# A change to a kernel

A Trainium2 kernel in raw Bass. Each change is traced through the code before it is run; then its result is given, and at the end why.

## The inputs

From the reference program:

~~~python
kernel_name = 'mk_decoder_preln_d2_seqx_r8_6b60b1'
~~~

The reference program's inputs, by name, type and shape:

~~~text
x: float32 [8, 256, 128]
ctx_1024: float32 [8, 256, 128]
L0_attn_Wq: float32 [128, 128]
L0_attn_Wk: float32 [128, 8]
L0_attn_Wv: float32 [128, 8]
L0_attn_Wo: float32 [128, 128]
L0_xattn_Wq: float32 [128, 128]
L0_xattn_bq: float32 [128]
L0_xattn_Wk: float32 [128, 128]
L0_xattn_bk: float32 [128]
L0_xattn_Wv: float32 [128, 128]
L0_xattn_bv: float32 [128]
L0_xattn_Wo: float32 [128, 128]
L0_xattn_bo: float32 [128]
L0_ffn_router_w: float32 [8, 128]
L0_ffn_w1: float32 [8, 512, 128]
L0_ffn_b1: float32 [8, 512]
L0_ffn_w2: float32 [8, 128, 512]
L0_ffn_b2: float32 [8, 128]
L1_attn_in_proj_w: float32 [384, 128]
L1_attn_in_proj_b: float32 [384]
L1_attn_out_proj_w: float32 [128, 256]
L1_attn_out_proj_b: float32 [128]
L1_attn_dyn_w: float32 [240, 128]
L1_attn_dyn_b: float32 [240]
L1_xattn_w_q: float32 [128, 128]
L1_xattn_w_kv: float32 [128, 256]
L1_xattn_w_proj: float32 [128, 128]
L1_xattn_w_rel: float32 [1, 16]
L1_ffn_scale: float32 [128]
L1_ffn_centroids: float32 [8, 128]
L1_ffn_up_w: float32 [8, 128, 512]
L1_ffn_down_w: float32 [8, 256, 128]
~~~

## The kernel

This version passes the check below. Parts that the changes do not touch are left out, as marked.

~~~python
from contextlib import ExitStack, contextmanager
import concourse.bass as bass
from concourse import mybir
F32 = mybir.dt.float32
BF16 = mybir.dt.bfloat16
F32R = mybir.dt.float32r
I32 = mybir.dt.int32
ALU = mybir.AluOpType
ACT = mybir.ActivationFunctionType
AX = mybir.AxisListType
P = 128
B, S, D = 8, 256, 128
H, HD = 16, 8
TILES = B * S // P
HALVES = S // P
LN_EPS = 1e-5
RMS_EPS = 1e-6
SCALE = HD ** -0.5
RSQRT_SEED = 1597463007.0
QUAD = 4
NQUAD = H // QUAD
SLOTS = 6
ROWS_QK = SLOTS * HD
ROW_REL = ROWS_QK
ROWS_MAX = 96
ROW_M = 96
ROWS_ALL = 98
VW = HD + 1
VCOLS = H * VW + 32
STACKS = 3
VBUFS = 4
SBANKS = 3
@contextmanager
def phase_semaphores(nc, name):
    taken = []
    def sem(nm):
        taken.append(nc.alloc_semaphore(f"{name}_{nm}"))
        return taken[-1]
    yield sem
    with nc.Block() as block:
        @block.gpsimd
        def _(pool):
            nc.clear_and_free_semaphores(taken)
def newton_rsqrt(eng, done, base, var, gain, eps, y, t):
    k = 0
    def step(ins):
        nonlocal k
        ins.then_inc(done, 1)
        k += 1
        eng.wait_ge(done, base + k)
    step(eng.tensor_scalar(t[0], var, gain, eps, ALU.mult, ALU.add))
    step(eng.tensor_scalar(y.bitcast(I32), t[0].bitcast(I32), -0.5, RSQRT_SEED, ALU.mult, ALU.add))
    for last in (False, True):
        step(eng.tensor_tensor(t[1], y, y, ALU.mult))
# ... lines 55 to 63 left out
NEWTON_STEPS = 12
SCORES_LAG = 6
TICK = (
# ... lines 67 to 69 left out
    (4, "xnt", 2, 0), (5, "read_xnt", 2, 0),
    (6, "qk", 2, 0), (7, "load", 1, 0), (7, "read_qk", 2, 0),
    (7, "pv", -2, 3), (8, "ot", -2, 1),
    (9, "v", 2, 0), (10, "read_v", 2, 0),
# ... lines 74 to 81 left out
    def add(kind, v, k=0):
        if 0 <= v < n:
            out.append((kind, v, k))
# ... lines 85 to 101 left out
def attention_phase(nc, name, x_all, ident, layers, ctxT, scratch, stackQ, stackK, Vp, first_load=None):
    n = B * len(layers)
    with ExitStack() as ctx:
        def sb(nm, shape, dt):
            return ctx.enter_context(nc.sbuf_tensor(f"{name}_{nm}", shape, dt))
        def ps(nm, shape):
            return ctx.enter_context(nc.psum_tensor(f"{name}_{nm}", shape, F32))
# ... lines 109 to 113 left out
        xn = sb("xn", [P, HALVES, D], F32)
# ... lines 115 to 130 left out
        W = []
# ... lines 132 to 155 left out
        s_w = sem("s_w")
# ... lines 157 to 168 left out
        s_xnT = sem("s_xnT")
        s_qk_mm = sem("s_qk_mm")
        s_qk = sem("s_qk")
        s_part = sem("s_part")
        s_parts = sem("s_parts")
        s_spill = sem("s_spill")
# ... lines 175 to 194 left out
        STEPS = attention_steps(n)
        n_w = sum(4 + (4 if i in biased else 0) for i in range(len(layers))) - 4
        def layer(v):
            return layers[v // B]
        def head_of(v, h):
            return 0 if layer(v)["mqa"] else h
        def loaded(v, half):
            shared = sum(layer(u)["mqa"] for u in range(v + 1))
            return 32 * (v + 1) - (16 * shared if half else 0)
        def stats(v):
            return min(v + 1, 2) + max(v - B + 1, 0)
        def stat_tiles(v):
            return {0: (0, HALVES), 1: (HALVES, TILES - HALVES)}.get(v, (HALVES * (v % B), HALVES))
        def misc_of(k):
            return miscB if k == 0 else miscA
        def kvT(v):
            if layer(v)["ctx"]:
                return ctxT[:, (v % B) * S:(v % B + 1) * S]
            return xnT[v % 2][:, :]
        block = ctx.enter_context(nc.Block())
        @block.sync
        def _(sp):
# ... lines 217 to 222 left out
            for lay, w in zip(layers, W):
                for k in ("wq", "wk", "wv", "wo"):
                    sp.dma_start(w[k][:, :], lay[k]).then_inc(s_w0 if w is W[0] else s_w, 16)
                if "bq" in w:
                    for k in ("bq", "bk", "bv"):
                        sp.dma_start(w[k][:, :], lay[k]).then_inc(s_w, 16)
                    sp.dma_start(w["bo"][:, 0, :], lay["bo"].partition_broadcast(P)).then_inc(s_w, 16)
            if first_load:
                sp.dma_start(ctxT[:, :], first_load["ctxT"]).then_inc(s_ctx, 16)
            if rel is not None:
                sp.wait_ge(s_rel, 9)
                for qk, at, src in ((0, 0, relrow[:, 0:3, :]), (1, 3, relrow[:, 0:3, :]),
                                    (0, 3, relrow[:, 4:5, :].to_broadcast([H, 3, S])),
                                    (1, 0, relrow[:, 3:4, :].to_broadcast([H, 3, S]))):
                    sp.dma_start(rel_scratch[qk, at:at + 3].rearrange("c h q -> h c q"), src).then_inc(s_rel_w, 16)
                sp.wait_ge(s_rel_w, 16 * 5)
                for i in range(STACKS):
                    for qk, dst in ((0, stackQ[i]), (1, stackK[i])):
                        sp.dma_start(dst[ROW_REL:ROW_REL + 6, :, :], rel_scratch[qk]).then_inc(s_relrows, 16)
            def load(v):
                if v >= STACKS:
                    sp.wait_ge(s_scores, H * (v - STACKS + 1))
                elif first_load:
                    sp.wait_ge(s_zeros, 2 * (v + 1))
                sp.wait_ge(s_spill, 96 * (v + 1))
                for half in range(2):
                    lo = half * H // 2
                    sp.dma_start(stackQ[v % STACKS][0:ROWS_QK, lo:lo + H // 2, :],
                                 scratch[v % 2, 0].rearrange("s (d h) q -> (s d) h q", h=H)[:, lo:lo + H // 2, :])\
                        .then_inc(s_load[half], 16)
                    if layer(v)["mqa"]:
                        nk = 1 - half
                    else:
                        nk = H // 2
                    if nk:
                        sp.dma_start(stackK[v % STACKS][0:ROWS_QK, lo:lo + nk, :],
                                     scratch[v % 2, 1].rearrange("s (d h) q -> (s d) h q", h=H)[:, lo:lo + nk, :])\
                            .then_inc(s_load[half], 16)
            for kind, v, k in STEPS:
                if kind == "read_qk":
                    sp.wait_ge(s_parts, v + 1)
                    if v >= 2:
                        sp.wait_ge(s_load[0], loaded(v - 2, 0))
                        sp.wait_ge(s_load[1], loaded(v - 2, 1))
                    parts = parts_[v % 2]
                    for qk, groups in ((0, ((0, 1, 3), (1, 1, 2), (2, 1, 1))), (1, ((0, 3, 1), (0, 2, 1), (0, 1, 1)))):
                        slot = 0
                        for part, many, times in groups:
                            src = parts[:, part:part + many, qk, :]
                            if times > 1:
                                src = parts[:, part:part + 1, qk, :].to_broadcast([P, times, S])
                            m = many * times
                            sp.dma_start(scratch[v % 2, qk, slot:slot + m].rearrange("s p q -> p s q"), src)\
                                .then_inc(s_spill, 16)
                            slot += m
                elif kind == "load":
                    load(v)
                elif kind == "read_negm":
                    sp.wait_ge(s_mlo, v + 1)
                    for c in range(2):
                        sp.dma_start(stackQ[v % STACKS][ROW_M + c:ROW_M + c + 1, :, :], mparts[:, c, :])\
                            .then_inc(s_mrows, 16)
        def cut(eng, v):
            qk32, parts = qk32_[v % 2], parts_[v % 2]
            eng.wait_ge(s_qk, v + 1)
            if v >= 1:
                eng.wait_ge(s_parts, v)
            if v >= 2:
                eng.wait_ge(s_spill, 96 * (v - 1))
            eng.tensor_tensor(parts[:, 1, :, :], qk32[:, :, :], parts[:, 0, :, :], ALU.subtract).then_inc(s_part, 1)
            eng.tensor_tensor(r32[:, :, :], qk32[:, :, :], parts[:, 0, :, :], ALU.subtract).then_inc(s_part, 1)
            eng.wait_ge(s_part, 2 * v + 2)
            eng.tensor_tensor(parts[:, 2, :, :], r32[:, :, :], parts[:, 1, :, :], ALU.subtract).then_inc(s_parts, 1)
        @block.gpsimd
        def _(pool):
            if first_load:
                pool.memset(ident[:, :], 0.0).then_inc(s_ident, 1)
                pool.wait_ge(s_ident, 1)
                pool.affine_select(out=ident[:, :], in_=ident[:, :], compare_op=ALU.not_equal, fill=1.0,
                                   base=0, pattern=[[-1, P]], channel_multiplier=1).then_inc(s_ident, 1)
                for t in Vp:
                    pool.memset(t[:, :, :], 1.0).then_inc(s_vones, 1)
            if rel is not None:
                pool.iota(pos[:, :], [[1, S]], base=0, channel_multiplier=0,
                          allow_small_or_imprecise_dtypes=True).then_inc(s_rel, 1)
            b1 = B * biased[0] if biased else 0
            for kind, v, k in STEPS:
                if kind == "stat" and v > 0:
                    lo, m = stat_tiles(v)
                    pool.wait_ge(s_stat, stats(v))
                    if v >= B:
                        pool.wait_ge(s_norm, v - B + 1)
                    newton_rsqrt(pool, s_newton, NEWTON_STEPS * (stats(v) - 1), mv[:, lo:lo + m, 1], 1.0, LN_EPS,
                                 rstd[:, lo:lo + m], [t[:, 0:m] for t in nt])
                elif kind == "read_qk":
                    cut(pool, v)
                    if v // B in biased:
                        xt = x_all[:, 2 * (v % B):2 * (v % B) + 2, :]
                        bo = W[v // B]["bo"][:, :, :].to_broadcast([P, HALVES, D])
                        if v == b1:
                            pool.wait_ge(s_bo, 1)
                        pool.wait_ge(s_norm, v + 1)
                        pool.tensor_tensor(xt, xt, bo, ALU.add).then_inc(s_xbias, 1)
                    if first_load and 1 <= v <= STACKS:
                        pool.wait_ge(s_parts, v + 1)
                        pool.memset(stackK[v - 1][ROW_M:ROWS_ALL, :, :], 1.0).then_inc(s_kones, 1)
                        pool.wait_ge(s_kones, v)
        @block.scalar
        def _(act):
            for kind, v, k in STEPS:
                if kind == "read_xnt":
                    act.wait_ge(s_xnT_mm, v + 1)
                    act.activation(xnT[v % 2][:, :], miscA[:, 0:S], ACT.Copy).then_inc(s_xnT, 1)
                    if v == 0:
                        for i in biased:
                            act.wait_ge(s_w, 16 * n_w)
                            if first_load:
                                act.wait_ge(s_ident, 2)
                            act.activation(W[i]["bvw"][:, :], ident[:, :], ACT.Identity, bias=W[i]["bv"][:, 0:1], scale=0.0)\
                                .then_inc(s_bvw, 1)
                elif kind == "read_qk":
                    act.wait_ge(s_qk_mm, v + 1)
                    qk32, parts = qk32_[v % 2], parts_[v % 2]
                    if v >= 2:
                        act.wait_ge(s_parts, v - 1)
                        act.wait_ge(s_spill, 96 * (v - 1))
                    w = W[v // B]
                    if "bq" in w:
                        if v == B * biased[0]:
                            act.wait_ge(s_w, 16 * n_w)
                        for c, bias in ((0, w["bq"]), (1, w["bk"])):
                            act.activation(qk32[:, c, :], miscB[:, c * S:(c + 1) * S], ACT.Identity, bias=bias[:, 0:1])
                            ins = act.activation(parts[:, 0, c, :], miscB[:, c * S:(c + 1) * S], ACT.Identity, bias=bias[:, 0:1])
                    else:
                        act.activation(qk32[:, :, :].rearrange("p a b -> p (a b)"), miscB[:, :], ACT.Copy)
                        ins = act.activation(parts[:, 0, :, :].rearrange("p a b -> p (a b)"), miscB[:, :], ACT.Copy)
                    ins.then_inc(s_qk, 1)
                elif kind == "read_v":
                    act.wait_ge(s_v_mm, v + 1)
                    if v == 0 and first_load:
                        act.wait_ge(s_vones, VBUFS)
                    if v >= VBUFS:
                        act.wait_ge(s_pv, NQUAD * (v - VBUFS + 1))
                    nh = 1 if layer(v)["mqa"] else H
                    act.activation(
                        Vp[v % VBUFS][:, :, 0:nh * VW].rearrange("p k (h w) -> p k h w", w=VW)[:, :, :, 0:HD],
                        miscB[:, 0:2 * P].rearrange("p (k c) -> p k c", k=2)[:, :, 0:nh * HD].rearrange("p k (h w) -> p k h w", w=HD),
                        ACT.Copy).then_inc(s_v, 1)
                elif kind == "scores":
                    m = H * v + k
                    act.wait_ge(s_scores, m + 1)
                    q = m // QUAD
                    if k % QUAD == 0 and q >= 2:
                        act.wait_ge(s_pv, q - 1)
                    act.activation(prob[q % 2][:, m % QUAD, :, :].rearrange("p b c -> p (b c)"),
                                   scoresP[m % SBANKS][:, :, :].rearrange("p b c -> p (b c)"),
                                   ACT.Exp, scale=SCALE).then_inc(s_exp, 1)
                elif kind == "ot":
                    act.wait_ge(s_pv, NQUAD * v + 2 * k + 2)
                    if v >= 1:
                        act.wait_ge(s_fin_mm, 2 * (v - 1) + k + 1)
                    act.activation(oT[k][:, :, :].rearrange("p a b -> p (a b)"),
                                   outP[:, :, :].rearrange("p a b -> p (a b)"), ACT.Copy).then_inc(s_oT, 1)
                elif kind == "read_ont":
                    act.wait_ge(s_ont_mm, v + 1)
                    if v >= 1:
                        act.wait_ge(s_out_mm, v)
                    act.activation(onT[:, :], miscA[:, 0:S], ACT.Copy).then_inc(s_onT, 1)
        @block.vector
        def _(dve):
            def clear(i):
                if first_load:
                    for t in (stackQ[i], stackK[i]):
                        dve.memset(t[0:ROW_M, :, :].rearrange("p h q -> p (h q)").bitcast(F32), 0.0).then_inc(s_zeros, 1)
# ... lines 397 to 400 left out
                def step(ins):
                    nonlocal k
                    ins.then_inc(s_rel, 1)
                    k += 1
                    dve.wait_ge(s_rel, k)
# ... lines 406 to 484 left out
        def _(pe):
            if first_load:
                pe.wait_ge(s_ident, 2)
            for kind, v, k in STEPS:
                if kind == "xnt":
# ... lines 490 to 492 left out
                    elif v >= 1:
                        pe.wait_ge(s_xnT, v)
                    if v == 1 and biased:
                        w = W[biased[0]]
# ... lines 497 to 502 left out
                elif kind == "qk":
                    pe.wait_ge(s_xnT, v + 1)
                    if v >= 4:
                        pe.wait_ge(s_on, 2 * (v - 4) + 1)
# ... lines 507 to 510 left out
                    if v == B:
                        pe.wait_ge(s_w, 16 * n_w)
                    if first_load and layer(v)["ctx"]:
                        pe.wait_ge(s_ctx, 16)
# ... lines 515 to 517 left out
                elif kind == "v":
                    pe.wait_ge(s_qk, v + 1)
                    nv = HD if layer(v)["mqa"] else D
                    for c in range(HALVES):
# ... lines 522 to 538 left out
                elif kind == "negm":
# ... lines 540 to 542 left out
                    else:
                        pe.wait_ge(s_xnT, min(v + 3, n))
                    for c in range(HALVES):
                        ins = pe.transpose(miscA[0:H, c * P:(c + 1) * P], mx[v % 2][:, c, :], ident[:, :])
# ... lines 547 to 574 left out
                elif kind == "fin":
# ... lines 576 to 581 left out
                    else:
                        pe.wait_ge(s_xnT, min(v + 5, n))
                        pe.wait_ge(s_mlo, min(v + 2, n))
                    for c in range(HALVES):
# ... lines 586 to 602 left out
def attention_buffers(nc):
    with ExitStack() as ctx:
        def sb(nm, shape, dt):
            return ctx.enter_context(nc.sbuf_tensor(nm, shape, dt))
        yield ([sb(f"stackQ{i}", [ROWS_ALL, H, S], BF16) for i in range(STACKS)],
               [sb(f"stackK{i}", [ROWS_ALL, H, S], BF16) for i in range(STACKS)],
               [sb(f"Vp{i}", [P, HALVES, VCOLS], F32) for i in range(VBUFS)])
CHUNKS = 4
CT = TILES // CHUNKS
CN = CT * P
E = 8
# ... lines 614 to 626 left out
        self.s_xnT = sem("s_xnT")
def norm_stats(dve, n, x_all):
    for c in range(CHUNKS):
        for i in range(CT * c, CT * c + CT):
            dve.bn_stats(n.bn[:, i, :], x_all[:, i, :]).then_inc(n.s_bn, 1)
        dve.wait_ge(n.s_bn, CT * (c + 1))
        for i in range(CT * c, CT * c + CT):
            ins = dve.bn_aggr(n.mv[:, i, :], n.bn[:, i, :])
        ins.then_inc(n.s_stat, 1)
FIRST = slice(0, CT)
REST = slice(CT, TILES)
def roots(pool, n, k, var, eps, out):
    newton_rsqrt(pool, n.s_newton, NEWTON_STEPS * k, var, 1.0, eps, out, [t[:, 0:var.shape[1]] for t in n.nt])
def norm_roots(pool, n, k, tiles):
    pool.wait_ge(n.s_stat, tiles.stop // CT)
    roots(pool, n, k, n.mv[:, tiles, 1], LN_EPS, n.rstd[:, tiles])
def norm_turn(pe, n, c, src, ident):
    pe.wait_ge(n.s_norm, c + 1)
    if c >= 2:
        pe.wait_ge(n.s_xnT, c - 1)
    for i in range(CT):
        ins = pe.transpose(n.turnP[c % 2][:, i * P:(i + 1) * P], src(i), ident[:, :])
    ins.then_inc(n.s_turn, 1)
def norm_copy(act, n, c):
    act.wait_ge(n.s_turn, c + 1)
    act.activation(n.xnT[:, c * CN:(c + 1) * CN], n.turnP[c % 2][:, :], ACT.Copy).then_inc(n.s_xnT, 1)
def ffn_phase(nc, name, x_all, ident, gated, experts, router, rms_scale, gate_scratch, out=None):
    n_up = 4
    n_down = 2 if gated else 4
    w_cols = experts.shape[2]
    M_COLS = (n_up + n_down) * P
    with ExitStack() as ctx:
        def sb(nm, shape, dt=F32):
            return ctx.enter_context(nc.sbuf_tensor(f"{name}_{nm}", shape, dt))
        def ps(nm, shape):
            return ctx.enter_context(nc.psum_tensor(f"{name}_{nm}", shape, F32))
# ... lines 663 to 665 left out
        xn = acc[:, :].rearrange("p (t d) -> p t d", d=D)
# ... lines 667 to 673 left out
        first = sb("first", [P, TILES, E])
# ... lines 675 to 677 left out
        at = sb("at", [P, TILES, 1])
# ... lines 679 to 716 left out
        s_spill = sem("s_spill")
# ... lines 718 to 738 left out
        U = 2 * CHUNKS
        PAIRS = E // 2
        def past(i, u, k=0, per_unit=1):
            return i * (U * per_unit) + (u + 2) * per_unit + k + 1
        def rms_roots(pool, g, k, tiles):
            pool.tensor_tensor(ms[:, tiles], n.mv[:, tiles, 1], n.rstd[:, tiles], ALU.mult).then_inc(s_ms, 1)
            pool.wait_ge(s_ms, 2 * g + 1)
            pool.tensor_tensor(ms[:, tiles], ms[:, tiles], n.rstd[:, tiles], ALU.mult).then_inc(s_ms, 1)
            pool.wait_ge(s_ms, 2 * g + 2)
            roots(pool, n, k, ms[:, tiles], RMS_EPS, rms[:, tiles])
        block = ctx.enter_context(nc.Block())
        @block.sync
        def _(sp):
            sp.dma_start(rT[:, :], router).then_inc(s_in, 16)
            if gated:
                sp.dma_start(scale_b[:, :], rms_scale.partition_broadcast(P)).then_inc(s_in, 16)
            for e in range(2):
                sp.dma_start(wts[e][:, :], experts[e]).then_inc(s_wts[e], 16)
            sp.wait_ge(s_gT, 1)
            sp.dma_start(gate_scratch, gT[:, :]).then_inc(s_spill, 16)
            sp.wait_ge(s_spill, 16)
            by_expert = gate_scratch.rearrange("(t e) p -> e t p", e=E)
            for e in range(2):
                sp.dma_start(gb[e][:, :, :], by_expert[e].partition_broadcast(P)).then_inc(s_gb[e], 16)
            with sp.Fori(0, PAIRS - 1) as i:
                for e in range(2):
                    sp.wait_ge(s_split[e], i + 1)
                    sp.dma_start(wts[e][:, :], experts[bass.ds(i * 2 + 2 + e, 1), :, :].rearrange("o p n -> p (o n)"))\
                        .then_inc(s_wts[e], 16)
                for e in range(2):
                    sp.wait_ge(s_y, past(i, CHUNKS * e + CHUNKS - 1))
                    sp.dma_start(gb[e][:, :, :], by_expert[bass.ds(i * 2 + 2 + e, 1), :, :]
                                 .rearrange("o t p -> (o t) p").partition_broadcast(P)).then_inc(s_gb[e], 16)
            if out is not None:
                for c in range(CHUNKS):
                    sp.wait_ge(s_x, c + 1)
                    tiles = slice(CT * c, CT * (c + 1))
                    sp.dma_start(out.rearrange("(t p) d -> p t d", p=P)[:, tiles, :], x_all[:, tiles, :]).then_inc(s_out, 16)
                sp.wait_ge(s_out, 16 * CHUNKS)
        @block.gpsimd
        def _(pool):
# ... lines 780 to 789 left out
            if gated:
                rms_roots(pool, 1, 3, REST)
            def columns(part):
                return slice(0, n_up * P) if part == 0 else slice(n_up * P, M_COLS)
            def split(e, part, k):
                cols = columns(part)
                one_b = one[:, :].to_broadcast([P, cols.stop - cols.start])
                pool.tensor_tensor(whi[e][:, cols], wts[e][:, cols], one_b, ALU.mult).then_inc(s_whi, 1)
                pool.wait_ge(s_whi, k)
                finish(e, part)
            def finish(e, part):
                cols = columns(part)
                ins = pool.tensor_tensor(wlo[e][:, cols], wts[e][:, cols], whi[e][:, cols].bitcast(F32), ALU.subtract)
                if part == 1 and not gated:
                    ins = pool.tensor_copy(bias[e][:, :], wts[e][:, M_COLS:w_cols])
                if part == 1:
                    ins.then_inc(s_split[e], 1)
# ... lines 807 to 810 left out
            if gated:
                for c in range(CHUNKS):
                    xt = x_all[:, CT * c:CT * c + CT, :]
                    pool.wait_ge(s_xh, c + 1)
                    pool.tensor_tensor(xt, xt, xn[:, CT * c:CT * c + CT, :], ALU.add).then_inc(s_skip, 1)
                pool.wait_ge(s_skip, CHUNKS)
                pool.wait_ge(n.s_norm, CHUNKS)
# ... lines 818 to 820 left out
            def add_up(i, u):
                cols = slice((u % CHUNKS) * CN, (u % CHUNKS + 1) * CN)
                pool.wait_ge(s_y, past(i, u))
                pool.wait_ge(s_acc, past(i, u - 2))
                pool.tensor_tensor(acc[:, cols], acc[:, cols], y[u % 2][:, :], ALU.add).then_inc(s_acc, 1)
# ... lines 826 to 840 left out
        def _(act):
            act.sem_inc(s_hi, 2 * n_down)
            if gated:
                act.sem_inc(s_sg, 2 * n_down)
            if gated:
                act.wait_ge(s_in, 32)
                act.activation(rT2[:, :], rT[:, :], ACT.Square).then_inc(s_rT2, 1)
            for e in range(2):
                act.wait_ge(s_wts[e], 16)
                act.activation(whi[e][:, :], wts[e][:, 0:M_COLS], ACT.Copy).then_inc(s_whi0, 1)
            def turned(c):
                cols = slice(c * CN, (c + 1) * CN)
                act.wait_ge(n.s_turn, c + 1)
                act.activation(n.xnT[:, cols], n.turnP[c % 2][:, :], ACT.Copy)
                act.activation(xhi[:, cols], n.turnP[c % 2][:, :], ACT.Copy).then_inc(n.s_xnT, 1)
            for c in range(CHUNKS):
                turned(c)
            def unit(i, u):
                if gated:
                    for k in range(n_down):
                        act.wait_ge(s_up, i * (U * n_up) + u * n_up + 2 * k + 1)
                        act.wait_ge(s_h, past(i, u - 1, k, n_down))
                        act.activation(sg[k][:, :], hP[2 * k][:, :], ACT.Silu).then_inc(s_sg, 1)
                for k in range(n_down):
                    if gated:
                        act.wait_ge(s_h, past(i, u, k, n_down))
                    else:
                        e = u // CHUNKS
                        act.wait_ge(s_up, i * (U * n_up) + u * n_up + k + 1)
                        act.wait_ge(s_lo, past(i, u, k - 2, n_down))
                        act.activation(h32[k % 2][:, :], hP[k][:, :], ACT.Gelu, bias=bias[e][:, k:k + 1])
                    if k == 0:
                        act.wait_ge(s_down, past(i, u - 2))
                    if gated:
                        act.activation(hhi[u % 2][:, k, :], h32[k % 2][:, :], ACT.Copy).then_inc(s_hi, 1)
                    else:
                        act.activation(hhi[u % 2][:, k, :], hP[k][:, :], ACT.Gelu, bias=bias[e][:, k:k + 1])\
                            .then_inc(s_hi, 1)
            unit(0, 0)
            if gated:
                act.wait_ge(n.s_norm, CHUNKS)
                for i in range(TILES):
                    if i:
                        act.wait_ge(s_sq, i)
                    act.activation(sq[:, :], xs[:, i, :], ACT.Square, accum_out=nx[:, i, :]).then_inc(s_sq, 1)
            else:
                act.wait_ge(s_route, ROUTE_TWO)
                act.activation(g2[:, :, :], best2[:, :, :], ACT.Exp).then_inc(s_ed, 1)
            for u in range(1, U):
                unit(0, u)
            with act.Fori(1, PAIRS) as i:
                for u in range(U):
                    unit(i, u)
        @block.vector
        def _(dve):
# ... lines 896 to 900 left out
            def norm(cs, k):
                for c in cs:
                    dve.wait_ge(n.s_newton, NEWTON_STEPS * (k + 1))
                    dve.wait_ge(n.s_stat, c + 1)
                    for i in range(CT * c, CT * c + CT):
                        ins = dve.tensor_scalar(xn[:, i, :], x_all[:, i, :], n.mv[:, i, 0:1], n.rstd[:, i:i + 1],
                                                ALU.subtract, ALU.mult)
                    ins.then_inc(s_xh if gated else n.s_norm, 1)
            def rms_norm(cs, k):
                for c in cs:
                    dve.wait_ge(s_in, 32)
                    dve.wait_ge(n.s_newton, NEWTON_STEPS * (k + 1))
                    dve.wait_ge(s_xh, c + 1)
                    for i in range(CT * c, CT * c + CT):
                        ins = dve.scalar_tensor_tensor(out=xs[:, i, :], in0=xn[:, i, :], scalar=rms[:, i:i + 1],
                                                       in1=scale_b[:, :], op0=ALU.mult, op1=ALU.mult)
                    ins.then_inc(n.s_norm, 1)
            def cut_tokens(cs):
                for c in cs:
                    cols = slice(c * CN, (c + 1) * CN)
                    dve.wait_ge(n.s_xnT, c + 1)
                    dve.tensor_tensor(xlo[:, cols], n.xnT[:, cols], xhi[:, cols].bitcast(F32), ALU.subtract)\
                        .then_inc(s_xlo, 1)
# ... lines 924 to 938 left out
            def route():
                k = 0
                def step(ins):
                    nonlocal k
                    ins.then_inc(s_route, 1)
                    k += 1
                    dve.wait_ge(s_route, k)
                full = [P, TILES, E]
                io = iota[:, :, :].to_broadcast(full)
                def first_of(values, extreme, reduce, onehot):
                    step(dve.tensor_reduce(extreme[:, :, :], values[:, :, :], AX.X, reduce))
                    step(dve.tensor_tensor(t8[:, :, :], values[:, :, :], extreme[:, :, :].to_broadcast(full), ALU.is_equal))
                    step(dve.scalar_tensor_tensor(out=t8[:, :, :], in0=t8[:, :, :], scalar=-float(E), in1=io,
                                                  op0=ALU.mult, op1=ALU.add))
                    step(dve.tensor_reduce(at[:, :, :], t8[:, :, :], AX.X, ALU.min))
                    step(dve.tensor_scalar(at[:, :, :], at[:, :, :], float(E), None, ALU.add))
                    ins = dve.tensor_tensor(onehot[:, :, :], io, at[:, :, :].to_broadcast(full), ALU.is_equal)
                    if onehot is gates:
                        ins.then_inc(s_gates, 1)
                    else:
                        step(ins)
# ... lines 960 to 968 left out
                else:
# ... lines 970 to 981 left out
                    step(dve.tensor_tensor(second[:, :, :], second[:, :, :], g2[:, :, :].to_broadcast(full), ALU.mult))
                    dve.tensor_tensor(gates[:, :, :], first[:, :, :], second[:, :, :], ALU.add).then_inc(s_gates, 1)
            def cut(i, u):
                if gated:
                    for k in range(n_down):
                        dve.wait_ge(s_sg, past(i, u, k, n_down))
                        dve.wait_ge(s_up, i * (U * n_up) + u * n_up + 2 * k + 2)
                        dve.wait_ge(s_lo, past(i, u - 1, k, n_down))
                        dve.tensor_tensor(h32[k][:, :], hP[2 * k + 1][:, :], sg[k][:, :], ALU.mult).then_inc(s_h, 1)
                for k in range(n_down):
                    dve.wait_ge(s_hi, past(i, u, k, n_down))
                    dve.tensor_tensor(hlo[u % 2][:, k, :], h32[k % 2][:, :], hhi[u % 2][:, k, :].bitcast(F32),
                                      ALU.subtract).then_inc(s_lo, 1)
            def combine(i, u):
                e, c = divmod(u % U, CHUNKS)
                if u >= 0 and c == 0:
                    dve.wait_ge(s_gb[e], i * 16 + 16)
                gate = gb[e][:, CT * c:CT * c + CT, :].rearrange("p t q -> p (t q)")
                dve.wait_ge(s_down, past(i, u))
                dve.wait_ge(s_acc, past(i, u - 2))
                if gated:
                    dve.tensor_tensor(y[u % 2][:, :], yP[u % 2][:, :], gate, ALU.mult).then_inc(s_y, 1)
                else:
                    dve.scalar_tensor_tensor(out=y[u % 2][:, :], in0=yP[u % 2][:, :], scalar=bias[e][:, n_up:n_up + 1],
                                             in1=gate, op0=ALU.add, op1=ALU.mult).then_inc(s_y, 1)
# ... lines 1007 to 1025 left out
        def _(pe):
            pe.sem_inc(s_down, 2)
            def product(dst, e, blk, hi, lo, start, stop):
                cols = slice(blk * P, (blk + 1) * P)
                pe.matmul(dst, whi[e][:, cols], hi, start=start, stop=False)
                pe.matmul(dst, whi[e][:, cols], lo, start=False, stop=False)
                return pe.matmul(dst, wlo[e][:, cols], hi, start=False, stop=stop)
# ... lines 1033 to 1045 left out
            def down(i, u):
                pe.wait_ge(s_y, past(i, u - 2))
                for k in range(n_down):
                    pe.wait_ge(s_lo, past(i, u, k, n_down))
                    ins = product(yP[u % 2][:, :], u // CHUNKS, n_up + k, hhi[u % 2][:, k, :], hlo[u % 2][:, k, :],
                                  k == 0, k == n_down - 1)
                ins.then_inc(s_down, 1)
            src = (lambda c, i: xs[:, CT * c + i, :]) if gated else (lambda c, i: xn[:, CT * c + i, :])
            norm_turn(pe, n, 0, lambda i: src(0, i), ident)
            pe.wait_ge(n.s_xnT, 1)
            pe.wait_ge(s_xlo, 1)
            up(0, 0)
            for c in range(1, CHUNKS):
                norm_turn(pe, n, c, lambda i: src(c, i), ident)
            pe.wait_ge(n.s_xnT, CHUNKS)
            pe.wait_ge(s_in, 32 if gated else 16)
            if gated:
# ... lines 1063 to 1073 left out
            pe.wait_ge(s_gates, 1)
            pe.transpose(n.turnP[0][:, 0:P], gates[:, :, :].rearrange("p t e -> p (t e)"), ident[:, :]).then_inc(s_gT_mm, 1)
            if gated:
                down(0, 0)
# ... lines 1078 to 1084 left out
            def back(c):
                pe.wait_ge(s_acc, past(PAIRS - 1, U - CHUNKS + c))
                if c >= 2:
                    pe.wait_ge(s_x, c - 1)
                for i in range(CT):
                    j = CT * c + i
                    ins = pe.transpose(n.turnP[c % 2][:, i * P:(i + 1) * P], acc[:, j * P:(j + 1) * P], ident[:, :])
                ins.then_inc(s_back, 1)
# ... lines 1093 to 1100 left out
ROUTE_TWO = 15
T = B
TAPS = 15
def across_phase(nc, name, x_all, ident, w_in, b_in, w_dyn, b_dyn, w_out, b_out):
    with ExitStack() as ctx:
        def sb(nm, shape, dt=F32):
            return ctx.enter_context(nc.sbuf_tensor(f"{name}_{nm}", shape, dt))
        def ps(nm, shape):
            return ctx.enter_context(nc.psum_tensor(f"{name}_{nm}", shape, F32))
        sem = ctx.enter_context(phase_semaphores(nc, name))
        n = Norm(sb, ps, sem)
        xn = [sb(f"xn{i}", [P, CT, D]) for i in range(2)]
# ... lines 1113 to 1139 left out
        s_w = sem("s_w")
# ... lines 1141 to 1144 left out
        s_vT = sem("s_vT")
# ... lines 1146 to 1170 left out
        HT = T // 2
        GROUPS = 2 * HALVES
        def pooled(m):
            return (m - T) // 2 if m >= T and m % 2 else None
        def group(g):
            half, j = divmod(g, 2)
            return half, range(HT * j, HT * (j + 1))
        def outD(m):
            return n.turnP[m % 2][:, 0:H * TAPS]
        def vTP(c):
            return (attP, convP)[c % 2][0].rearrange("p t d -> p (t d)")
        block = ctx.enter_context(nc.Block())
        @block.sync
        def _(sp):
            sp.dma_start(win[:, :], w_in).then_inc(s_w, 16)
            sp.dma_start(bv[:, :], b_in[2 * D:].rearrange("(p o) -> p o", o=1)).then_inc(s_w, 16)
            sp.dma_start(wdyn[:, :], w_dyn).then_inc(s_w, 16)
            sp.dma_start(bin_b[:, :], b_in.partition_broadcast(P)).then_inc(s_w, 16)
            sp.dma_start(bdyn_b[:, :], b_dyn.partition_broadcast(P)).then_inc(s_w, 16)
            sp.dma_start(wout[:, :, :], w_out.rearrange("(c k) n -> k c n", k=P)).then_inc(s_w, 16)
            sp.dma_start(bout_b[:, 0, :], b_out.partition_broadcast(P)).then_inc(s_w, 16)
        @block.gpsimd
        def _(pool):
            norm_roots(pool, n, 0, FIRST)
            norm_roots(pool, n, 1, REST)
            pool.wait_ge(s_w, 112)
            pool.wait_ge(n.s_norm, CHUNKS)
            pool.tensor_tensor(x_all[:, :, :], x_all[:, :, :], bout_b[:, :, :].to_broadcast([P, TILES, D]), ALU.add)\
                .then_inc(s_xb, 1)
            def tap_less_max(half):
                pool.wait_ge(s_tmax, half + 1)
                pool.wait_ge(s_dyn, T * (half + 1))
                pool.tensor_tensor(taps[half][:, :, :], taps[half][:, :, :],
                                   tstat[:, :, :].to_broadcast([P, T * H, TAPS]), ALU.subtract).then_inc(s_tsub, 1)
            def tap_norm(half):
                pool.wait_ge(s_trec, half + 1)
                pool.wait_ge(s_texp, half + 1)
                rec = trec[half][:, :, :, :].rearrange("p t h o -> p (t h) o").to_broadcast([P, T * H, TAPS])
                pool.tensor_tensor(taps[half][:, :, :], taps[half][:, :, :], rec, ALU.mult).then_inc(s_taps, 1)
            def convolve(g):
                half, ts = group(g)
                pool.wait_ge(s_taps, half + 1)
                pool.wait_ge(s_qkv, T * (half + 1))
                tap = taps[half][:, :, :].rearrange("p (t h) k -> p t h k", h=H)
                for t in ts:
                    m = half * T + t
                    if m >= 2:
                        pool.wait_ge(s_conv, m - 1)
                    w = tap[:, t, :, T - 1 - t:2 * T - 1 - t].rearrange("p h (s o) -> p s h o", o=1)
                    pool.tensor_tensor(cproduct[m % 2][:, :, :].rearrange("p s (h d) -> p s h d", d=HD),
                                       qkv[half][:, :, 2 * D:].rearrange("p s (h d) -> p s h d", d=HD),
                                       w.to_broadcast([P, T, H, HD]), ALU.mult).then_inc(s_cprod, 1)
            tap_less_max(0)
            tap_norm(0)
            tap_less_max(1)
            def score_products(g):
                for m in range(HT * g, HT * (g + 1)):
                    if pooled(m) is not None:
                        half, t = divmod(m, T)
                        pool.wait_ge(s_qkv, T * (half + 1))
                        if pooled(m) >= 2:
                            pool.wait_ge(s_score, m - HT + 1)
                        q = qkv[half][:, t:t + 1, 0:D].to_broadcast([P, T, D])
                        pool.tensor_tensor(pproduct[pooled(m) % 2][:, :, :], q, qkv[half][:, :, D:2 * D], ALU.mult)\
                            .then_inc(s_pprod, 1)
            convolve(0)
            tap_norm(1)
            for g in range(1, GROUPS):
                score_products(g)
                convolve(g)
        @block.scalar
        def _(act):
            for c in range(CHUNKS):
                norm_copy(act, n, c)
            act.wait_ge(s_w, 112)
            for c in range(CHUNKS):
                act.wait_ge(s_vT_mm, c + 1)
                act.activation(vT[:, c * CN:(c + 1) * CN], vTP(c), ACT.Identity, bias=bv[:, 0:1]).then_inc(s_vT, 1)
            def tap_exp(half):
                act.wait_ge(s_tsub, half + 1)
                tap = taps[half][:, :, :].rearrange("p a b -> p (a b)")
                act.activation(tap, tap, ACT.Exp).then_inc(s_texp, 1)
            def convolved(g):
                half, j = divmod(g, 2)
                act.wait_ge(s_conv, HT * (g + 1))
                act.activation(cat[half][:, HT * j:HT * (j + 1), 1, :], convP[g % 2], ACT.Copy).then_inc(s_convn, 1)
            def score_exp(g):
                half, ts = group(g)
                act.wait_ge(s_amax, 2 * g + 2)
                flat = score[half][:, ts.start:ts.stop, :, :].rearrange("p a b c -> p (a b c)")
                act.activation(flat, flat, ACT.Exp, scale=SCALE).then_inc(s_aexp, 1)
            def turned(ms):
                for m in ms:
                    act.wait_ge(s_cat_mm, m + 1)
                    if m >= 2:
                        act.wait_ge(s_out_mm, m - 1)
                    act.activation(catT[m % 2][:, :, :], catP[m % 2], ACT.Copy).then_inc(s_cat, 1)
            tap_exp(0)
            tap_exp(1)
            for g in range(GROUPS + 2):
                if g >= 2:
                    turned(range(HT * (g - 2), HT * (g - 1)))
                if g < GROUPS:
                    score_exp(g)
                    convolved(g)
        @block.vector
        def _(dve):
            norm_stats(dve, n, x_all)
            for c in range(CHUNKS):
                dve.wait_ge(n.s_newton, NEWTON_STEPS * min(c + 1, 2))
                dve.wait_ge(n.s_stat, c + 1)
                if c >= 2:
                    dve.wait_ge(n.s_turn, c - 1)
                for i in range(CT):
                    j = CT * c + i
                    ins = dve.tensor_scalar(xn[c % 2][:, i, :], x_all[:, j, :], n.mv[:, j, 0:1], n.rstd[:, j:j + 1],
                                            ALU.subtract, ALU.mult)
                ins.then_inc(n.s_norm, 1)
            dve.wait_ge(s_w, 112)
            def projected(m):
                half, t = divmod(m, T)
                dve.wait_ge(s_in_mm, m + 1)
                dve.tensor_tensor(qkv[half][:, t, :], inP[m % 2][:, :], bin_b[:, :], ALU.add).then_inc(s_qkv, 1)
            def tap_logits(m):
                half, t = divmod(m, T)
                dve.wait_ge(s_dyn_mm, m + 1)
                flat = taps[half][:, :, :].rearrange("p (t h) k -> p t (h k)", h=H)
                dve.tensor_tensor(flat[:, t, :], outD(m), bdyn_b[:, :], ALU.add).then_inc(s_dyn, 1)
            def tap_max(half):
                dve.wait_ge(s_dyn, T * (half + 1))
                if half:
                    dve.wait_ge(s_tsub, 1)
                dve.tensor_reduce(tstat[:, :, :], taps[half][:, :, :], AX.X, ALU.max).then_inc(s_tmax, 1)
            def tap_sum(half):
                dve.wait_ge(s_texp, half + 1)
                flat = trec[half][:, :, :, :].rearrange("p t h o -> p (t h) o")
                dve.tensor_reduce(flat, taps[half][:, :, :], AX.X, ALU.add).then_inc(s_tsum, 1)
                dve.wait_ge(s_tsum, half + 1)
                dve.reciprocal(flat, flat).then_inc(s_trec, 1)
            def scores(m):
# ... lines 1311 to 1318 left out
                else:
                    q = qkv[half][:, t:t + 1, 0:D].to_broadcast([P, T, D])
                    src = product[m % 2]
                    dve.tensor_tensor(src[:, :, :], q, qkv[half][:, :, D:2 * D], ALU.mult).then_inc(s_prod, 1)
                    dve.wait_ge(s_prod, sum(pooled(i) is None for i in range(m + 1)))
                dve.tensor_reduce(score[half][:, t, :, :], src[:, :, :].rearrange("p s (h d) -> p s h d", d=HD),
                                  AX.X, ALU.add).then_inc(s_score, 1)
            def less_max(g):
                half, ts = group(g)
                ts = slice(ts.start, ts.stop)
                by_source = score[half][:, ts, :, :].rearrange("p t s h -> p t h s")
                dve.wait_ge(s_score, HT * (g + 1))
                dve.tensor_reduce(astat[half][:, ts, 0, :].rearrange("p t (h o) -> p t h o", o=1), by_source, AX.X, ALU.max)\
                    .then_inc(s_amax, 1)
                dve.wait_ge(s_amax, 2 * g + 1)
                dve.tensor_tensor(score[half][:, ts, :, :], score[half][:, ts, :, :],
                                  astat[half][:, ts, :, :].to_broadcast([P, HT, T, H]), ALU.subtract).then_inc(s_amax, 1)
            def weight_sum(g):
                half, ts = group(g)
                rec = arec[half][:, ts.start:ts.stop, :, :]
                by_source = score[half][:, ts.start:ts.stop, :, :].rearrange("p t s h -> p t h s")
                dve.tensor_reduce(rec, by_source, AX.X, ALU.add).then_inc(s_asum, 1)
                dve.wait_ge(s_asum, g + 1)
                dve.reciprocal(rec, rec).then_inc(s_arec, 1)
            def weigh(m):
                half, t = divmod(m, T)
                dve.wait_ge(s_aexp, m // HT + 1)
                if m >= 2:
                    dve.wait_ge(s_att, m - 1)
                w = score[half][:, t, :, :].rearrange("p s (h o) -> p s h o", o=1)
                dve.tensor_tensor(wproduct[m % 2][:, :, :].rearrange("p s (h d) -> p s h d", d=HD),
                                  qkv[half][:, :, 2 * D:].rearrange("p s (h d) -> p s h d", d=HD),
                                  w.to_broadcast([P, T, H, HD]), ALU.mult).then_inc(s_weigh, 1)
            def normalise(g):
                half, ts = group(g)
                dve.wait_ge(s_att, HT * (g + 1))
                dve.wait_ge(s_arec, g + 1)
                dve.tensor_tensor(cat[half][:, ts.start:ts.stop, 0, :].rearrange("p t (h d) -> p t h d", d=HD),
                                  attP[g % 2].rearrange("p t (h d) -> p t h d", d=HD),
                                  arec[half][:, ts.start:ts.stop, :, :].to_broadcast([P, HT, H, HD]), ALU.mult)\
                    .then_inc(s_attn, 1)
            def residual(g):
                for m in range(HT * g, HT * (g + 1)):
                    half, t = divmod(m, T)
                    dve.wait_ge(s_out_mm, m + 1)
                    if m == 0:
                        dve.wait_ge(s_xb, 1)
                    xt = x_all[:, HALVES * t + half, :]
                    dve.tensor_tensor(xt, outP[m % 2], xt, ALU.add).then_inc(s_x, 1)
# ... lines 1368 to 1375 left out
            tap_max(1)
            for g in range(GROUPS + 2):
                for t in range(HT):
                    if g < GROUPS:
                        scores(HT * g + t)
                    if 1 <= g <= GROUPS:
                        weigh(HT * (g - 1) + t)
                    if g >= 2 and t == 0:
                        normalise(g - 2)
                    if g >= 2 and t == 2:
                        residual(g - 2)
                if g < GROUPS:
                    less_max(g)
                if g == 0:
                    tap_sum(1)
                elif g <= GROUPS:
                    weight_sum(g - 1)
        @block.tensor
        def _(pe):
            def into(m):
                half, t = divmod(m, T)
                at = (HALVES * t + half) * P
                if m >= 2:
                    pe.wait_ge(s_qkv, m - 1)
                pe.matmul(inP[m % 2][:, :], n.xnT[:, at:at + P], win[:, :], start=True, stop=True).then_inc(s_in_mm, 1)
            norm_turn(pe, n, 0, lambda i: xn[0][:, i, :], ident)
            pe.wait_ge(s_w, 112)
            pe.wait_ge(n.s_xnT, 1)
            into(0)
            into(1)
            for c in range(1, CHUNKS):
                norm_turn(pe, n, c, lambda i: xn[c % 2][:, i, :], ident)
            for c in range(CHUNKS):
                pe.wait_ge(n.s_xnT, c + 1)
                if c >= 2:
                    pe.wait_ge(s_vT, c - 1)
                pe.matmul(vTP(c), win[:, 2 * D:], n.xnT[:, c * CN:(c + 1) * CN], start=True, stop=True).then_inc(s_vT_mm, 1)
            pe.wait_ge(s_vT, CHUNKS)
            for m in range(HALVES * T):
                half, t = divmod(m, T)
                at = (HALVES * t + half) * P
                if m >= 2:
                    pe.wait_ge(s_dyn, m - 1)
                pe.matmul(outD(m), vT[:, at:at + P], wdyn[:, :], start=True, stop=True).then_inc(s_dyn_mm, 1)
                if m + 2 < HALVES * T:
                    into(m + 2)
            pe.wait_ge(s_dyn, HALVES * T)
            def add_up(dst, product, ready, m, done, taken):
                g = m // HT
                if m % HT == 0 and g >= 2:
                    pe.wait_ge(taken, g - 1)
                pe.wait_ge(ready, m + 1)
                for s in range(T):
                    ins = pe.matmul(dst[g % 2][:, m % HT, :], ident[:, :], product[m % 2][:, s, :],
                                    start=(s == 0), stop=(s == T - 1))
                ins.then_inc(done, 1)
            def turn(m):
                half, t = divmod(m, T)
                g = m // HT
                pe.wait_ge(s_attn, g + 1)
                pe.wait_ge(s_convn, g + 1)
                if m >= 2:
                    pe.wait_ge(s_cat, m - 1)
                for c in range(2):
                    ins = pe.transpose(catP[m % 2][:, c, :], cat[half][:, t, c, :], ident[:, :])
                ins.then_inc(s_cat_mm, 1)
            def output(m):
                pe.wait_ge(s_cat, m + 1)
                if m >= 2:
                    pe.wait_ge(s_x, m - 1)
                for c in range(2):
                    ins = pe.matmul(outP[m % 2], catT[m % 2][:, c, :], wout[:, c, :], start=(c == 0), stop=(c == 1))
                ins.then_inc(s_out_mm, 1)
            def outputs(ms):
                turn(ms[0])
                for m in ms:
                    if m + 1 in ms:
                        turn(m + 1)
                    output(m)
# ... lines 1455 to 1462 left out
def build_decoder(nc, a, out):
    with ExitStack() as ctx:
        def sb(name, shape, dt=F32):
            return ctx.enter_context(nc.sbuf_tensor(name, shape, dt))
        x_all = sb("x_all", [P, TILES, D])
        ident = sb("ident", [P, P])
        ctxT = sb("ctxT_sb", [P, B * S])
        part_scratch = nc.dram_tensor("part_scratch", [2, 2, SLOTS, P, S], BF16, kind="Internal").ap()
        rel_scratch = nc.dram_tensor("rel_scratch", [2, 6, H, S], BF16, kind="Internal").ap()
        gate_scratch = nc.dram_tensor("gate_scratch", [TILES * E, P], F32, kind="Internal").ap()
# ... lines 1473 to 1475 left out
        relative = {k: a[f"relative_{k}"] for k in ("wq", "wk", "wv", "wo", "w_rel")}
        attention_phase(nc, "self_cross", x_all, ident,
                        [{**shared, "mqa": True, "ctx": False}, {**cross, "mqa": False, "ctx": True}],
                        ctxT, part_scratch, stackQ, stackK, Vp, first_load={"x": a["x"], "ctxT": a["ctxT"]})
# ... lines 1480 to 1486 left out
def kernel(**inputs):
# ... lines 1488 to 1491 left out
    def by_dim(w):
        return w.reshape(-1, H, HD).transpose(0, 2, 1).reshape(-1, D)
    def blocks(w):
        e, k, n = w.shape
        return w.reshape(e, k // P, P, n).transpose(0, 2, 1, 3).reshape(e, P, -1)
    w_kv = i["L1_xattn_w_kv"]
    arrays = {
        "x": i["x"].reshape(-1, D), "ctxT": i["ctx_1024"].reshape(-1, D).T,
        "shared_wq": by_dim(i["L0_attn_Wq"]), "shared_wk": by_dim(np.tile(i["L0_attn_Wk"], (1, H))),
# ... lines 1501 to 1518 left out
    aps = {k: nc.dram_tensor(k, v.shape, mybir.dt.from_np(v.dtype), kind="ExternalInput").ap() for k, v in arrays.items()}
    out = nc.dram_tensor("out", (B * S, D), F32, kind="ExternalOutput").ap()
# ... lines 1521 to 1524 left out
~~~

## The check

Each version is built for the chip and then run in the instruction-level simulator with its race detector on. The run must end, and the outputs must be finite and agree with the reference within bounds. A version can fail by a data race, a semaphore race, a deadlock, NaN or inf, wrong values, a read of memory that it has not written, or a refusal by the build. The simulator fills memory that was never written with NaN and refuses most reads of bytes that still belong to an earlier tile.

## Change 1, to the kernel above

~~~diff
--- before.py
+++ after.py
@@ -21,6 +21,7 @@
 NQUAD = H // QUAD
 SLOTS = 6
 ROWS_QK = SLOTS * HD
+PART_SLOTS = (((0, 1, 3), (1, 2, 3)), ((3, 1, 2), (0, 4, 2)), ((5, 1, 1), (2, 1, 1)))
 ROW_REL = ROWS_QK
 ROWS_MAX = 96
 ROW_M = 96
@@ -260,21 +261,18 @@
                             .then_inc(s_load[half], 16)
             for kind, v, k in STEPS:
                 if kind == "read_qk":
-                    sp.wait_ge(s_parts, v + 1)
                     if v >= 2:
                         sp.wait_ge(s_load[0], loaded(v - 2, 0))
                         sp.wait_ge(s_load[1], loaded(v - 2, 1))
                     parts = parts_[v % 2]
-                    for qk, groups in ((0, ((0, 1, 3), (1, 1, 2), (2, 1, 1))), (1, ((0, 3, 1), (0, 2, 1), (0, 1, 1)))):
-                        slot = 0
-                        for part, many, times in groups:
-                            src = parts[:, part:part + many, qk, :]
+                    for part, (made, count) in enumerate(((s_qk, v + 1), (s_part, 2 * v + 1), (s_parts, v + 1))):
+                        sp.wait_ge(made, count)
+                        for qk, (first, step, times) in enumerate(PART_SLOTS[part]):
+                            src = parts[:, part:part + 1, qk, :]
                             if times > 1:
-                                src = parts[:, part:part + 1, qk, :].to_broadcast([P, times, S])
-                            m = many * times
-                            sp.dma_start(scratch[v % 2, qk, slot:slot + m].rearrange("s p q -> p s q"), src)\
-                                .then_inc(s_spill, 16)
-                            slot += m
+                                src = src.to_broadcast([P, times, S])
+                            to = scratch[v % 2, qk, first:first + step * (times - 1) + 1:step]
+                            sp.dma_start(to.rearrange("s p q -> p s q"), src).then_inc(s_spill, 16)
                 elif kind == "load":
                     load(v)
                 elif kind == "read_negm":
@@ -1240,12 +1238,16 @@
                 convolve(g)
         @block.scalar
         def _(act):
-            for c in range(CHUNKS):
-                norm_copy(act, n, c)
-            act.wait_ge(s_w, 112)
-            for c in range(CHUNKS):
+            def v_copy(c):
                 act.wait_ge(s_vT_mm, c + 1)
                 act.activation(vT[:, c * CN:(c + 1) * CN], vTP(c), ACT.Identity, bias=bv[:, 0:1]).then_inc(s_vT, 1)
+            norm_copy(act, n, 0)
+            act.wait_ge(s_w, 112)
+            v_copy(0)
+            for c in range(1, CHUNKS):
+                norm_copy(act, n, c)
+            for c in range(1, CHUNKS):
+                v_copy(c)
             def tap_exp(half):
                 act.wait_ge(s_tsub, half + 1)
                 tap = taps[half][:, :, :].rearrange("p a b -> p (a b)")
@@ -1403,18 +1405,24 @@
             pe.wait_ge(n.s_xnT, 1)
             into(0)
             into(1)
-            for c in range(1, CHUNKS):
-                norm_turn(pe, n, c, lambda i: xn[c % 2][:, i, :], ident)
-            for c in range(CHUNKS):
+            def v_into(c):
                 pe.wait_ge(n.s_xnT, c + 1)
                 if c >= 2:
                     pe.wait_ge(s_vT, c - 1)
                 pe.matmul(vTP(c), win[:, 2 * D:], n.xnT[:, c * CN:(c + 1) * CN], start=True, stop=True).then_inc(s_vT_mm, 1)
-            pe.wait_ge(s_vT, CHUNKS)
+            v_into(0)
+            for c in range(1, CHUNKS):
+                norm_turn(pe, n, c, lambda i: xn[c % 2][:, i, :], ident)
             for m in range(HALVES * T):
                 half, t = divmod(m, T)
-                at = (HALVES * t + half) * P
-                if m >= 2:
+                tile = HALVES * t + half
+                at = tile * P
+                if m in range(0, 2 * (CHUNKS - 1), 2):
+                    v_into(m // 2 + 1)
+                pe.wait_ge(s_vT, tile // CT + 1)
+                if m < 2:
+                    pe.wait_ge(n.s_xnT, CHUNKS - 1 + m)
+                else:
                     pe.wait_ge(s_dyn, m - 1)
                 pe.matmul(outD(m), vT[:, at:at + P], wdyn[:, :], start=True, stop=True).then_inc(s_dyn_mm, 1)
                 if m + 2 < HALVES * T:
~~~

### Trace

1. The hunks, in order.
 - Constant `PART_SLOTS` is added: per part, a (first, step, times) triple for Q and for K.
 - SP `read_qk`: the leading `s_parts` wait goes. Each part gets its own wait (`s_qk`, `s_part`, `s_parts`) and two DMAs into `scratch[v % 2, qk, ...]` that increment `s_spill`.
 - Across phase, ACT: `v_copy(0)` moves ahead of `norm_copy` 1 to 3, and the `s_w` wait moves with it.
 - Across phase, PE: `v_into(0)` moves before turns 1 to 3, and `v_into(1..3)` into the m loop. `wait_ge(s_vT, CHUNKS)` becomes per tile, and m = 0 and 1 gain `n.s_xnT` waits. Touched: `attP[0]`, `convP[0]`, `turnP`, `vT`.

2. Does the slot table keep the products?
 - Old Q slots 0..5 hold parts 0,0,0,1,1,2. Old K slots hold 0,1,2,0,1,0. The pairs are 00, 01, 02, 10, 11, 20.
 - New Q: part 0 in 0,1,2; part 1 in 3,4; part 2 in 5.
 - New K: part 0 at 1,3,5; part 1 at 0,4; part 2 at 2. K by slot is 1,0,2,0,1,0.
 - The new pairs are 01, 00, 02, 10, 11, 20: the same six, with slots 0 and 1 exchanged. A contraction over all 48 rows gives the same sum up to rounding order.
 - Whether some row range shorter than that is used lies in the left-out `scores` lines. The printed constant `ROWS_MAX = 96` covers all of them.

3. Are the slices legal and complete? K part 0 is `1:6:2`, three slots; K part 1 is `0:5:4`, two slots; single ones are `5:6:1` and `2:3:1`. All lie inside SLOTS = 6, and all 12 slots are written once. The destination is DRAM with three dims (p, s, q) and contiguous q, 128 partitions outermost. The source is [P,1,S], repeated where times > 1. The Trainium skill's DMA page allows a source to repeat. Both sides are BF16, so there is no cast on the SP queue.

4. Does the spill count hold? 3 parts × 2 = 6 DMAs, 96 per v. ACT waits 96*(v-1), `load(v)` waits 96*(v+1), and `cut` waits 96*(v-1): unchanged and still met. For v = 0, `load(0)` wants 96. `load(v)` comes before the spills of v+1 in the tick (offset 1 ahead of offset 2 at position 7). So 96*(v+1) is the total issued up to then, and a later DMA cannot fill it.

5. Is part 0 finished at `s_qk >= v+1`? ACT increments `s_qk` on its last `parts[:, 0]` write. ACT is strict FIFO, so the earlier c = 0 write is done too. The pool's `cut` reads the same bytes behind the same count. The early DMA only reads part 0, as does the pool. The next write of that buffer, ACT at v+2, waits for `s_spill` 96*(v+1). Closed.

6. Is part 1 finished at `s_part >= 2v+1`?
 - In `cut`, the `parts[:, 1]` write gives 2v+1 and the `r32` write gives 2v+2, both on the pool with no wait between them. Could the second increment come first?
 - By the skill's GPSIMD page each core runs its instructions in order, and an instruction completes only when all eight cores are done. The first therefore completes no later than the second.
 - Counts before v are settled, because `cut(v)` waits for `s_parts >= v`, which follows the `s_part` 2v wait. For v = 0 the wait is 1, for v = 5 it is 11, for v = 15 it is 31; each is the parts-1 increment.
 - Part 2 waits for `s_parts` v+1 as before.

7. What did the removed leading `s_parts` wait carry? The two `s_load` waits now run before it. They protect `scratch[v % 2]` against the reads of load v-2. `load(v-1)` is issued ahead of `read_qk(v)`, so its increments can add to `s_load`. From v = 2 on, every spill DMA still comes after both `s_load` waits and an `s_qk` wait. `s_qk >= v+1` carries the ACT, PE and earlier ordering that `s_parts` carried, since `s_parts` adds only the pool's own work. The order before the DMA writes is thus kept. No new cycle arises: `s_qk` and `s_part` are predecessors of `s_parts`, on which SP already stopped. How `attention_steps` orders the other kinds is left out.

8. Across phase, start.
 - PE: turn(0), `s_w` 112, xnT 1, into(0), into(1), then `v_into(0)` writes `attP[0]` and sets `s_vT_mm` 1. ACT: copy 0, `s_w`, `v_copy(0)` at `s_vT_mm` 1, then copy 1. No wait of PE between them depends on ACT beyond xnT 1.
 - Turn(1) needs `s_norm` 2, turn(2) xnT 1, turn(3) xnT 2. ACT's copy 1 needs `s_turn` 2, already issued. DVE's norm c = 2 needs `s_turn` 1, and c = 3 needs 2. No cycle.
 - `s_w` = 7 × 16 = 112 covers `bv`.

9. Might `attP[0]`/`convP[0]` share a bank with `turnP` or `inP`, given the hidden allocation? Each `vTP` is 4×128 fp32, a whole 2 KiB bank. In the passing version `v_into(0)` and `v_into(1)` wait only for xnT 1 and 2 with turns 2 and 3 unread and no `s_qkv` wait, so sharing would already be a race there. Hence the banks are separate, and ACT reading `attP[0]` beside PE's transposes does not collide.

10. The m loop.
 - m=0: `v_into(1)` with xnT 2 into `convP[0]`. Tile 0 needs `s_vT` 1. xnT 3 means chunk 2 has been copied out of `turnP[0]`, which `outD(0)` overwrites. into(2) reads tile 4, chunk 1, covered.
 - m=1: tile 2, `s_vT` 1, xnT 4 frees `turnP[1]` of chunk 3. into(3) reads tile 6.
 - m=2: `v_into(2)` waits for `s_vT` 1, so `attP[0]` has been read. Tile 4 needs `s_vT` 2, and ACT reaches `v_copy(1)` after copies 2 and 3, whose turns are issued. `s_dyn` 1 frees `turnP[0]`.
 - m=4: `v_into(3)` waits `s_vT` 2. Tile 8 needs 3; `v_into(2)` was issued at m=2.
 - m=6: tile 12 needs 4; `v_into(3)` was issued at m=4.
 - m=8: tile 1 needs 1. m=15: tile 15 needs 4, already held.
 - `range(0, 6, 2)` gives exactly chunks 1, 2, 3.

11. The removed `s_vT` CHUNKS wait also guarded the first `add_up` into `attP[0]`/`convP[0]`, which has no `taken` wait for g < 2. PE has waited for `s_vT` 4 at m=6, before any `add_up`. Closed. DVE's `projected`/`tap_logits` calls are partly left out, but PE's relative order of `into` and `outD` is unchanged.

12. Weighing. No fault was found. The riskiest access is the spill of `parts[:, 1]` at `s_part >= 2v+1`, closed by the in-order increment of `cut`. Next is `outD(0)` over `turnP[0]`, closed by `pe.wait_ge(n.s_xnT, CHUNKS - 1 + m)`. Remaining doubt lies in step 7's shared `s_load` count and in unseen users of the slot order. The forecast is a pass.

Verdict before the run: it passes the check (chance of passing: 87 in 100).

### Result

The version passed the check.

## Why change 1 passed

A near version failed with a data race:

~~~text
PsumBankConflict: PSUM bank conflict (core 0): PE WRITE(across_turnP0) and the earlier Activation READ(across_turnP0) both use PSUM bank 0, partitions 0-31, and nothing orders them: the earlier instruction is Activation instruction #656 and engine PE is only synchronized with Activation instructions through #655.
Prior Instruction I-7638 : ACT Activation wait:S[across_s_turn]>=3 out=[dt.float32@across_xnT_set+1024:[[2048, 128], [1, 512]]] in=[dt.float32@across_turnP0_set:[[512, 128], [1, 512]], 0, 1, 0] func=ActivationFunctionType.Copy  update:S[across_s_xnT]++1
[cut]
~~~

From that version to this one:

~~~diff
--- before.py
+++ after.py
@@ -1421,5 +1421,7 @@
                     v_into(m // 2 + 1)
                 pe.wait_ge(s_vT, tile // CT + 1)
-                if m >= 2:
+                if m < 2:
+                    pe.wait_ge(n.s_xnT, CHUNKS - 1 + m)
+                else:
                     pe.wait_ge(s_dyn, m - 1)
                 pe.matmul(outD(m), vT[:, at:at + P], wdyn[:, :], start=True, stop=True).then_inc(s_dyn_mm, 1)
~~~

The passing kernel issued every `v_into` and then `pe.wait_ge(s_vT, CHUNKS)` before any `outD(m)`. ACT also finished all four `norm_copy` calls before its first V copy, so any `s_vT` count implied that both `turnP` banks had been read. The change breaks both: `v_copy(0)` runs after `norm_copy(act, n, 0)` alone, and PE asks only for `pe.wait_ge(s_vT, tile // CT + 1)`.

At m = 0 PE holds `n.s_xnT` 2 from `v_into(1)` and `s_vT` 1. `outD(0)` writes `turnP[0]`, whose last reader is `norm_copy` of chunk 2, which raises `n.s_xnT` to 3. `outD(1)` writes `turnP[1]`, read last by chunk 3, count 4. The line `pe.wait_ge(n.s_xnT, CHUNKS - 1 + m)` asks for exactly 3 and 4. From m = 2 on, `s_dyn` covers reuse of the banks.

The near version lacks that line. Its message names the ACT read of `across_turnP0` with `wait:S[across_s_turn]>=3`, the copy of chunk 2, as instruction #656, while PE is ordered only through #655. The rule comes from the message and the PSUM page: two engines on one bank and quadrant must be ordered. The page adds that the chip does not arbitrate.

The early spills hold too: `s_qk`, `s_part` 2v+1 and `s_parts` each follow the write of their part.

The trace in hindsight. The forecast was right. Step 10 decided it: `xnT` 3 frees `turnP[0]` for `outD(0)` and 4 frees `turnP[1]`, the very wait that the near version lacks. Recounted, 12 slots, 96 per v, `s_w` 112 and the `s_vT` needs of 1, 1, 2, 3, 4 all agree. 

Step 2 leaned on the left-out `scores` and step 7 on the left-out `attention_steps`. The pass settles in the simulator the doubt about the exchanged slots. Step 7 also left `load(v-1)` able to add to `s_load` while `loaded(v - 2, ...)` is awaited. The simulator accepted that. The DMA page warns about two DMAs in flight on one semaphore, and a chip run of this is not run.

To carry over. When a full-count wait is split into per-tile waits and the reading engine's copies are reordered, list every PSUM bank the first iterations overwrite, and check that a remaining wait covers that bank's last reader.
